# A change to a kernel

A Trainium2 kernel in raw Bass. Each change is traced through the code before it is run; then its result is given, and at the end why.

## The kernel

This version passes the check below. Parts that the changes do not touch are left out, as marked.

~~~python
from contextlib import ExitStack
import concourse.bass as bass
from concourse import mybir
ALU = mybir.AluOpType
ACT = mybir.ActivationFunctionType
AX = mybir.AxisListType
F32 = mybir.dt.float32
BF16 = mybir.dt.bfloat16
I32 = mybir.dt.int32
F16 = mybir.dt.float16
class Steps:
    def __init__(self, engine, semaphore):
        self.engine, self.semaphore, self.base, self.count = engine, semaphore, 0, 0
    def mark(self, instruction):
        instruction.then_inc(self.semaphore, 1)
        self.count += 1
        return self.count
    def wait(self, mark):
        self.engine.wait_ge(self.semaphore, self.base + mark)
def metaformer_block(nc, x, Wq, Wk, Wv, Wp, bp, lif_w, Wg, W1, b1, W2, b2, out):
    T, B, N, C = x.shape
    TB = T * B
    E, _, HID = W1.shape
    HB = HID // 128
    HEADS = 8
    D = C // HEADS
    NPAD = 64
    PAIRS = TB // 2
    LN1_EPS, LN2_EPS, GATE_EPS = 1e-6, 1e-5, 1e-6
    TOK = TB * N
    TILES = TOK // 128
    R = 7
    G = TILES // R
    SB = 8
    BLOCKS = TB // SB
    BC = SB * N
    LAG = 7
    SLOTS = BLOCKS + LAG
    assert C == 128 and TB == 128 and HID % 128 == 0 and TOK % (128 * R) == 0 and N <= NPAD and BC <= 512
    W = R * 128
    CUTS = [(0, 4), (4, R)]
    BT = BLOCKS // T
    Y_PARTS = 7
    Y_PART = N // Y_PARTS
    assert N % Y_PARTS == 0 and Y_PARTS <= SB
    ROWS = 256
    HALVES = ROWS // 128
    CAP = TOK + ROWS
    PIECES = 2 * TOK // ROWS + E - 1
    PIECES += -PIECES % 4
    PAYLOAD = C + 2
    SKIPPED = 2.0 ** 20
    COUNTS = -(-TOK // ROWS)
    assert 2 * TOK % ROWS == 0
    AHEAD = 2
    DEEP = 4
# ... lines 57 to 59 left out
    def norm1_block(g):
        return W * g // BC
    def norm2_block(g):
        return (W * (g + 1) - 1) // BC
    norm1_slot = {g: norm1_block(g) - 3 for g in range(G)}
    norm2_slot = {g: norm2_block(g) + LAG + 1 for g in range(G)}
    END = max(norm2_slot.values()) + 4
    def gate_group(slot, behind):
        return [g for g in range(G) if norm2_slot[g] + behind == slot]
    def ring_items(slot):
        early, late = [], []
        for g in range(G):
            if (norm1_slot[g] + 1 if norm1_slot[g] > -1 else -1) == slot:
                (early if slot < 0 else late).extend([("turn", 0, g, c) for c in range(2)])
        if slot + 1 < BLOCKS:
            early += [("qkv", w, slot + 1, 0) for w in range(3)]
        if 0 <= slot + 1 - LAG < BLOCKS:
            late.insert(0, ("qkv", 3, slot + 1 - LAG, 0))
        for g in gate_group(slot, 1):
            late += [("turn", 1, g, c) for c in range(2)]
        return early, late
    def moves(slot, late):
        t, c = slot // BT - 1, slot % BT
        if not 0 <= t < T:
            return []
        return {(0, True): [(t, 0)], (1, False): [(t, 1)], (1, True): [(t, 2), (t, 3)]}.get((c, late), [])
    def norms(slot):
        return ([(0, g) for g in range(G) if max(norm1_slot[g], -1) == slot]
                + [(1, g) for g in range(G) if norm2_slot[g] == slot])
# ... lines 89 to 96 left out
    with ctx:
        def sb(name, shape, dt=F32):
            return ctx.enter_context(nc.sbuf_tensor(name, shape, dt))
        def sem(name):
            return ctx.enter_context(nc.semaphore(name))
        PS = ctx.enter_context(nc.psum_tensor("PS", [128, 8, 512], F32))
        RING, KVT_BANK, KV_BANK, Y_BANK, GATE_BANK, PERM_BANK = 0, 2, 3, 5, 6, 7
        X = sb("X", [128, TILES, C])
        XD = sb("XD", [128, R, C])
        XN = sb("XN", [128, R, C])
        xT = sb("xT", [128, TOK])
        spikes = [sb(f"spikes{i}", [128, 3, SB, NPAD], BF16) for i in range(2)]
        H = [sb(f"H{i}", [128, 4, SB, N]) for i in range(3)]
        U = sb("U", [128, 4, N])
        VV = sb("VV", [128, 4, N])
        OM = sb("OM", [128, 4, N])
        KVT = [sb(f"KVT{i}", [128, 2, 4, 128], BF16) for i in range(2)]
        KV = [sb(f"KV{i}", [128, 4, 2, 128], BF16) for i in range(2)]
        Y = sb("Y", [128, C, PAIRS], F16)
        HY = sb("HY", [128, N, B])
        VY = sb("VY", [128, N, B])
# ... lines 118 to 143 left out
        XG = [sb(f"XG{i}", [128, R, PAYLOAD]) for i in range(2)]
# ... lines 145 to 148 left out
        chosen = sb("chosen", [128, R + 1, E], BF16)
        before = sb("before", [128, 128], BF16)
        all_ones = sb("all_ones", [128, 128], BF16)
        filled = sb("filled", [128, E])
        place = [sb(f"place{i}", [128, 2, R], I32) for i in range(2)]
# ... lines 154 to 181 left out
        by_expert = nc.dram_tensor("by_expert", (E * CAP + ROWS, PAYLOAD), F32, kind="Internal").ap()
        by_token = nc.dram_tensor("by_token", (2 * TOK, C), F32, kind="Internal").ap()
# ... lines 184 to 217 left out
        res_added = sem("res_added")
        logits_done = sem("logits_done")
        gate_in = sem("gate_in")
        gate_exp = sem("gate_exp")
        logits_used = sem("logits_used")
        chosen_ready = sem("chosen_ready")
        ranked = sem("ranked")
        place_ready = sem("place_ready")
        scattered = [sem(f"scattered{i}") for i in range(2)]
        pieces_ready = sem("pieces_ready")
        padded = sem("padded")
        piece_in = [sem(f"piece_in{i}") for i in range(DEEP)]
        piece_read = sem("piece_read")
# ... lines 231 to 245 left out
        PERM = [(n, min(n + 14, N)) for n in range(0, N, 14)]
        @block.sync
        def _(sp):
# ... lines 249 to 267 left out
            for i in range(2):
                sp.wait_ge(scattered[i], 16 * 2 * R * ((G + 1 - i) // 2))
            with sp.Fori(0, PIECES // DEEP) as i:
                for b in range(DEEP):
# ... lines 272 to 285 left out
        def _(pool):
# ... lines 287 to 290 left out
            pool.memset(Y[:], 0.0).then_inc(consts, 1)
            steps.wait(3)
            one = ones[:, 0, 0:128]
            pool.affine_select(out=identf[:], in_=one, compare_op=ALU.is_equal, fill=0.0, base=0,
# ... lines 295 to 299 left out
            steps.count += 1
            steps.wait(steps.count)
            pool.memset(shift[64:128, 0, :], 0.0).then_inc(consts, 1)
            pool.memset(shift[0:64, 1, :], 0.0).then_inc(consts, 1)
# ... lines 304 to 307 left out
            m = steps.mark(m1)
            steps.wait(m)
            pool.affine_select(out=mask[:], in_=mask[:], compare_op=ALU.is_ge, fill=0.0, base=D - 1,
                               pattern=[[D, HEADS], [0, D]], channel_multiplier=-1).then_inc(consts, 1)
# ... lines 312 to 319 left out
            for table, pattern, channel in ((twice_token, [[256, TILES]], 2), (region, [[CAP, E]], 0),
                                            (counts_at, [[ROWS, COUNTS]], 0), (piece_no, [[1, PIECES]], 0)):
                pool.iota(table[:], pattern=pattern, base=0, channel_multiplier=channel,
                          allow_small_or_imprecise_dtypes=True).then_inc(consts, 1)
            pool.memset(chosen[:], 0.0).then_inc(consts, 1)
            m = steps.mark(pool.memset(pad_rows[:], 0.0))
            steps.wait(m)
            pool.memset(pad_rows[:, :, C:C + 1], SKIPPED).then_inc(consts, 1)
            def normalise(phase, g):
# ... lines 329 to 334 left out
                m = steps.mark(pool.tensor_tensor(XD[:], rows, bc(0), ALU.subtract))
                steps.wait(m)
                if phase == 0:
                    if g:
                        pool.wait_ge(xt_turned, max(norm_rank[0, g - 1] + 1, 1))
                    dst = XN[:]
                else:
                    if g >= 2:
                        pool.wait_ge(scattered[g % 2], 16 * 2 * R * (g // 2))
                        pool.wait_ge(xt_turned, norm_rank[1, g - 2] + 1)
                    m = steps.mark(pool.tensor_copy(XG[g % 2][:, :, C], twice_token[:, R * g:R * g + R]))
                    steps.wait(m)
                    dst = XG[g % 2][:, :, 0:C]
                pool.tensor_tensor(dst, XD[:], bc(5), ALU.mult).then_inc(xn_ready, 1)
            def scatter(g):
                pool.wait_ge(place_ready, 2 * g + 2)
                pool.wait_ge(xn_ready, norm_rank[1, g] + 1)
                for r in range(R):
                    for k in range(2):
                        pool.indirect_dma_start(by_expert, bass.IndirectOffsetOnAxis(
                            ap=place[g % 2][:, k, r:r + 1], axis=0), XG[g % 2][:, r, :], None).then_inc(scattered[g % 2], 16)
            for slot in range(-1, END):
                for x_ in norms(slot):
                    normalise(*x_)
                for g in gate_group(slot, 3):
                    scatter(g)
            last_row = pool.alloc_register("last_row")
# ... lines 362 to 371 left out
        NCONST = 16
        @block.scalar
        def _(act):
# ... lines 375 to 385 left out
            def spread(phase, g):
                act.wait_ge(var_ready, norm_rank[phase, g] + 1)
                cols = slice(R * g, R * g + R)
                nc.scalar.activation(ln[:, phase, 4, cols], ln[:, phase, 3, cols], ACT.Sqrt,
                                     bias=(lneps1, lneps2)[phase][:], scale=1.0 / C).then_inc(std_ready, 1)
            def copy_item(item):
                kind, w, b, c = item
                n = item_rank[item]
                act.wait_ge(ring_done, n + 1)
                bank = PS[:, RING + n % 2, :]
                if kind == "turn":
                    k0, k1 = (R * b + x for x in CUTS[c])
                    nc.scalar.activation(xT[:, 128 * k0:128 * k1], bank[:, 0:128 * (k1 - k0)],
                                         ACT.Copy).then_inc(ring_copied, 1)
                    return
                slot = b + (LAG if w == 3 else 0)
                if slot >= 3:
                    act.wait_ge(block_done, slot - 2)
                dst = H[slot % 3][:, w].rearrange("p s n -> p (s n)")
                src = bank[:, 0:BC]
                if w == 3:
                    nc.scalar.activation(dst, src, ACT.Identity, scale=sg[:, 4:5],
                                         bias=bsg[:, 0:1]).then_inc(ring_copied, 1)
                else:
                    nc.scalar.activation(dst, src, ACT.Copy, scale=sg[:, w:w + 1]).then_inc(ring_copied, 1)
            def copy_kvt(i):
                act.wait_ge(kvt_turned, i + 1)
                if i >= 2:
                    act.wait_ge(kv_done, i - 1)
                nc.scalar.activation(KVT[i % 2][:].rearrange("p w a c -> p (w a c)"), PS[:, KVT_BANK, :].bitcast(BF16),
                                     ACT.Copy).then_inc(kvt_copied, 1)
            def copy_y(i):
                for half in range(2):
                    act.wait_ge(y_done, 2 * i + half + 1)
                    for par in range(2):
                        rows = slice(64 * par, 64 * par + N)
                        src = PS[rows, Y_BANK, :].rearrange("p (i h c) -> p i h c", i=2, h=2)[:, :, par, :]
                        p0 = 4 * i + 2 * half
                        nc.scalar.activation(Y[rows, :, p0:p0 + 2].rearrange("p c i -> p i c"), src,
                                             ACT.Copy, scale=D ** -0.5).then_inc(y_copied, 1)
            def copy_perm(t, c):
                if t and c == 0:
                    act.wait_ge(hy_used, Y_PARTS * t)
                n0, n1 = PERM[c]
                act.wait_ge(perm_done, len(PERM) * t + c + 1)
                k = n1 - n0
                src = PS[:, PERM_BANK, 0:k * B].rearrange("p (n h j) -> p n h j", n=k, h=2)
                dst = HY[:, n0:n1, :].rearrange("p n (j h) -> p n h j", h=2)
                nc.scalar.activation(dst, src, ACT.Copy, scale=sg[:, 3:4]).then_inc(perm_copied, 1)
            def gate_exponents(g):
                act.wait_ge(gate_in, g + 1)
                nc.scalar.activation(gate[:, 1], gate[:, 0], ACT.Exp).then_inc(gate_exp, 1)
                nc.scalar.activation(gate1[:, 2], gate1[:, 1], ACT.Exp).then_inc(gate_exp, 1)
            for slot in range(-1, END):
                if slot < 0:
# ... lines 441 to 448 left out
                if 1 <= slot <= BLOCKS:
                    copy_y(slot - 1)
                for part in moves(slot, True):
                    copy_perm(*part)
                for it in ring[slot][1]:
                    copy_item(it)
                if slot >= 0:
                    for x_ in norms(slot):
                        spread(*x_)
                for g in gate_group(slot, 2):
                    gate_exponents(g)
            def gelu(j, b):
                act.wait_ge(down_done, j + 1)
                act.wait_ge(b1_set, j + 1)
                for hb in range(HB):
                    act.wait_ge(up_done, HB * (j + AHEAD) + hb + 1)
                    nc.scalar.activation(hid[b][:, hb, :], PS[:, hb, 0:ROWS], ACT.Gelu,
                                         bias=b1_now[b][:, hb:hb + 1]).then_inc(gelu_done, 1)
            with act.Fori(0, PIECES // DEEP) as i:
                for b in range(DEEP):
                    gelu(DEEP * i + b, b % 2)
        @block.vector
        def _(v):
# ... lines 472 to 475 left out
            def chain(ins):
                steps.wait(do(ins))
            v.wait_ge(lw_exp, 1)
            chain(v.tensor_scalar(osg[:], sg[:], 1.0, None, ALU.add))
            chain(v.reciprocal(sg[:], osg[:]))
            chain(v.tensor_scalar(osg[:], sg[:], -1.0, 1.0, ALU.mult, ALU.add))
            v.wait_ge(w_in, 16 * 7)
            v.tensor_tensor(bsg[:], bp_c[:], sg[:, 4:5], ALU.mult).then_inc(sg_ready, 1)
            def norm_stats(phase, g):
                steps.wait(row_stats_step[0])
                s = stats[:, R * g:R * g + R, :].rearrange("p n s -> p s n")
                l = ln[:, phase, :, R * g:R * g + R]
                a = do(v.tensor_tensor(l[:, 1, :], s[:, 1, :], s[:, 4, :], ALU.subtract))
                b = do(v.tensor_tensor(l[:, 0, :], s[:, 1, :], s[:, 4, :], ALU.add))
                c = do(v.tensor_tensor(l[:, 2, :], s[:, 2, :], s[:, 5, :], ALU.add))
                steps.wait(c)
                d = do(v.tensor_tensor(l[:, 1, :], l[:, 1, :], l[:, 1, :], ALU.mult))
                chain(v.tensor_scalar(l[:, 0, :], l[:, 0, :], 0.5, None, ALU.mult))
                v.scalar_tensor_tensor(l[:, 3, :], l[:, 1, :], C / 4.0, l[:, 2, :], ALU.mult,
                                       ALU.add).then_inc(var_ready, 1)
            row_stats_step = [0]
            def row_stats(g, rows):
                for k in rows:
                    row_stats_step[0] = do(v.bn_stats(stats[:, R * g + k, :], X[:, R * g + k, :]))
            def fill(slot, st, late):
                for phase, g in norms(slot):
                    if phase == 0 and st < R and not late:
                        if st == 0:
                            v.wait_ge(x_ready, g + 1)
                        row_stats(g, [st])
                    elif phase == 1 and late and st == 2:
                        add_residual(g)
                    elif phase == 1 and late and st > 2:
                        row_stats(g, range(2 * st - 6, min(2 * st - 4, R)))
            def y_part(t, part, stage):
                cols = slice(Y_PART * part, min(Y_PART * part + Y_PART, N))
                rows = lambda a: a[:, cols, :].rearrange("p n b -> p (n b)")
                if stage == 0:
                    v.wait_ge(perm_copied, len(PERM) * (t + 1))
                    y_step[0] = do(v.scalar_tensor_tensor(rows(HY), rows(VY), osg[:, 3:4], rows(HY), ALU.mult,
                                                          ALU.add))
                elif stage == 1:
                    if t >= 2:
                        v.wait_ge(ring_done, item_rank["qkv", 3, BT * (t - 1) - 1, 0] + 1)
                    steps.wait(y_step[0])
                    v.tensor_scalar(rows(ysp[t % 2]), rows(HY), 1.0, None, ALU.is_ge).then_inc(ysp_ready, 1)
                else:
                    v.scalar_tensor_tensor(rows(VY), rows(HY), 1.0, rows(HY), ALU.is_lt, ALU.mult
                                           ).then_inc(hy_used, 1)
            y_step = [0]
            def norm_spread(phase, g):
                l = ln[:, phase, :, R * g:R * g + R]
                v.wait_ge(std_ready, norm_rank[phase, g] + 1)
                v.reciprocal(l[:, 5, :], l[:, 4, :]).then_inc(rstd_ready, 1)
            def add_residual(g):
                v.wait_ge(osp_turned, g + 1)
                rows = X[:, R * g:R * g + R, :].rearrange("p n c -> p (n c)")
                v.wait_ge(xn_ready, norm_rank[0, g] + 1)
                v.tensor_tensor(rows, PS[:, PERM_BANK, :].bitcast(BF16)[:, 0:W], rows,
                                ALU.add).then_inc(res_added, 1)
                v.wait_ge(res_added, g + 1)
            v.wait_ge(w_ready, 1)
# ... lines 538 to 544 left out
            v.sem_inc(rows_ready, AHEAD)
            steps.wait(m)
            do(v.memset(OM[:], 1.0))
            do(v.memset(U[:], 0.0))
            steps.wait(steps.count)
            for w, col in enumerate((0, 1, 2, 4)):
                do(v.tensor_scalar(OM[:, w, :], OM[:, w, :], osg[:, col:col + 1], None, ALU.mult))
            v.memset(VY[:], 0.0).then_inc(wp_split, 1)
            steps.wait(steps.count)
            def mask_kv(i):
                v.wait_ge(kv_done, i + 1)
                if i >= 2:
                    v.wait_ge(y_done, 2 * i - 2)
                src = PS[:, KV_BANK:KV_BANK + 2, :].rearrange("p h (i c) -> p h i c", i=4)
                dst = KV[i % 2][:].rearrange("p i h c -> p h i c")
                mb = mask[:].rearrange("p h d -> p (h d)").unsqueeze(1).to_broadcast([128, 8, 128])
                mb = mb.rearrange("p (h i) c -> p h i c", h=2)
                v.tensor_tensor(dst, src, mb, ALU.mult).then_inc(kv_masked, 1)
            small = PS[:, GATE_BANK, 0:(R + 1) * E].rearrange("p (r e) -> p r e", e=E)
            lg = small[:, 0:R, :]
            rk = rank[:].unsqueeze(1).to_broadcast([128, R, E])
            bc = lambda a: a.unsqueeze(2).to_broadcast([128, R, E])
            def choose(g):
                d, ex, t, hit1, d2, hit2 = (gate[:, k] for k in range(6))
                top, top2, e2, r1, r2, _ = (gate1[:, k] for k in range(6))
                v.wait_ge(logits_done, g + 1)
                chain(v.tensor_reduce(top, lg, AX.X, ALU.max))
                chain(v.tensor_tensor(d, lg, bc(top), ALU.subtract))
                chain(v.scalar_tensor_tensor(t, d, 0.0, rk, ALU.is_ge, ALU.mult))
                chain(v.tensor_reduce(r1, t, AX.X, ALU.max))
                if g >= 2:
                    v.wait_ge(scattered[g % 2], 16 * 2 * R * (g // 2))
                do(v.tensor_copy(XG[g % 2][:, :, C + 1], r1))
                chain(v.tensor_tensor(hit1, t, bc(r1), ALU.is_equal))
                chain(v.scalar_tensor_tensor(d2, hit1, -1e30, d, ALU.mult, ALU.add))
                v.tensor_reduce(top2, d2, AX.X, ALU.max).then_inc(gate_in, 1)
                v.wait_ge(gate_in, g + 1)
                chain(v.tensor_tensor(t, d2, bc(top2), ALU.is_equal))
                chain(v.tensor_tensor(t, t, rk, ALU.mult))
                chain(v.tensor_reduce(r2, t, AX.X, ALU.max))
                chain(v.tensor_tensor(hit2, t, bc(r2), ALU.is_equal))
                v.tensor_tensor(chosen[:, 0:R, :], hit1, hit2, ALU.add).then_inc(chosen_ready, 1)
            def rank_rows(g):
                d, ex, t, hit1, d2, hit2, t2 = (gate[:, k] for k in range(7))
                top, top2, e2, r1, r2, den = (gate1[:, k] for k in range(6))
                share = score[:, R * g:R * g + R, :]
                v.wait_ge(gate_exp, 2 * g + 2)
                a = do(v.tensor_reduce(den, ex, AX.X, ALU.add))
                v.wait_ge(ranked, g + 1)
                b = do(v.tensor_tensor(t, small[:, 0:R, :], filled[:].unsqueeze(1).to_broadcast([128, R, E]),
                                       ALU.add))
                steps.wait(a)
                a = do(v.scalar_tensor_tensor(den, den, GATE_EPS, e2, ALU.mult, ALU.add))
                steps.wait(b)
                do(v.tensor_tensor(filled[:], small[:, R, :], filled[:], ALU.add))
                b = do(v.tensor_tensor(d2, t, hit1, ALU.mult))
                c = do(v.tensor_tensor(t2, t, hit2, ALU.mult))
                steps.wait(a)
                a = do(v.tensor_scalar(den, den, 1.0, None, ALU.add))
                if g >= 2:
                    v.wait_ge(scattered[g % 2], 16 * 2 * R * (g // 2))
                steps.wait(b)
                with nc.allow_low_precision(reason="whole numbers below 2 ** 24"):
                    v.tensor_reduce(place[g % 2][:, 0, :], d2, AX.X, ALU.add).then_inc(place_ready, 1)
                    steps.wait(c)
                    v.tensor_reduce(place[g % 2][:, 1, :], t2, AX.X, ALU.add).then_inc(place_ready, 1)
                steps.wait(a)
                chain(v.reciprocal(share[:, :, 0], den))
                chain(v.tensor_tensor(share[:, :, 1], e2, share[:, :, 0], ALU.mult))
            v.wait_ge(consts, NCONST)
            chain(v.tensor_copy(filled[:], region[:]))
            for slot in range(-1, END):
                if 0 <= slot < SLOTS:
                    lo = 0 if slot < BLOCKS else 3
                    hi = 4 if slot >= LAG else 3
                    h, cur = H[slot % 3], slice(lo, hi)
                    last = ("qkv", 3, slot - LAG, 0) if slot >= LAG else ("qkv", 2, slot, 0)
                    v.wait_ge(ring_copied, item_rank[last] + 1)
                    for st in range(SB):
                        m = do(v.tensor_tensor(h[:, cur, st, :], U[:, cur, :], h[:, cur, st, :],
                                               ALU.add))
                        fill(slot, st, False)
                        y_turn = slot % BT == 2 and 0 < slot // BT <= T and st < Y_PARTS
                        if y_turn:
                            y_part(slot // BT - 1, st, 0)
                        if st == 5 and 1 <= slot <= BLOCKS:
                            mask_kv(slot - 1)
                        steps.wait(m)
                        m = do(v.scalar_tensor_tensor(VV[:, cur, :], h[:, cur, st, :], 1.0,
                                                      h[:, cur, st, :], ALU.is_lt, ALU.mult))
                        if y_turn:
                            y_part(slot // BT - 1, st, 1)
                        steps.wait(m)
                        m = do(v.tensor_tensor(U[:, cur, :], VV[:, cur, :], OM[:, cur, :], ALU.mult))
                        if y_turn:
                            y_part(slot // BT - 1, st, 2)
                        fill(slot, st, True)
                        steps.wait(m)
                    if slot < BLOCKS:
                        if slot >= 2:
                            v.wait_ge(y_done, 2 * (slot - 1))
                        out_s = spikes[slot % 2][:, :, :, 0:N]
                        m = v.tensor_scalar(out_s, h[:, 0:3, :, :], 1.0, None,
                                            ALU.is_ge)
                        m.then_inc(block_done, 1)
                    if slot >= LAG:
                        ob = slot - LAG
                        m = v.tensor_scalar(osp[:, BC * ob:BC * ob + BC],
                                            h[:, 3].rearrange("p s n -> p (s n)"), 1.0, None, ALU.is_ge)
                        m.then_inc(osp_ready, 1)
                        if slot >= BLOCKS:
                            v.wait_ge(osp_ready, ob + 1)
                            v.sem_inc(block_done, 1)
                for phase, g in norms(slot):
                    if not 0 <= slot < SLOTS:
                        if phase == 0:
                            v.wait_ge(x_ready, g + 1)
                        else:
                            add_residual(g)
                        row_stats(g, range(R))
                    norm_stats(phase, g)
                for x_ in norms(slot):
                    norm_spread(*x_)
                for g in gate_group(slot, 3):
                    rank_rows(g)
                for g in gate_group(slot, 2):
                    choose(g)
            spread_to = lambda a, n: a.unsqueeze(1).to_broadcast([128, n, E])
            chain(v.tensor_tensor(count1[:, 0], filled[:], region[:], ALU.subtract))
            chain(v.tensor_tensor(tally[:], counts_at[:].unsqueeze(1).to_broadcast([128, E, COUNTS]),
                                  count1[:, 0].unsqueeze(2).to_broadcast([128, E, COUNTS]), ALU.is_lt))
            chain(v.tensor_reduce(count1[:, 1], tally[:], AX.X, ALU.add))
            chain(v.tensor_tensor(tally[:, :, 0:E], upto[:], spread_to(count1[:, 1], E), ALU.mult))
            chain(v.tensor_reduce(count1[:, 2], tally[:, :, 0:E], AX.X, ALU.add))
            chain(v.tensor_scalar(count1[:, 3], count1[:, 1], -float(ROWS), float(CAP), ALU.mult, ALU.add))
            chain(v.tensor_tensor(passed[:, 0], piece_no[:].unsqueeze(2).to_broadcast([128, PIECES, E]),
                                  spread_to(count1[:, 2], PIECES), ALU.is_ge))
# ... lines 682 to 694 left out
            def expert_of(j):
                return v.value_load(piece_expert[0:1, bass.ds(j, 1)], min_val=0, max_val=E - 1)
            def set_w1(j, b, e):
                v.wait_ge(up_done, HB * (j + 1))
                v.tensor_copy(w_now[b % 2][:, 0, :], W1_s[:].rearrange("p e h -> p (e h)")[:, bass.ds(e * HID, HID)]
                              ).then_inc(w1_set, 1)
            def copy_turned(j, b):
                v.wait_ge(piece_turned, j + 1)
                v.tensor_copy(rows_T[b % 2][:], PS[:, 6 + b % 2, 0:ROWS]).then_inc(piece_copied, 1)
            def set_w2(j, b, e):
                v.wait_ge(down_done, j + 1)
                v.tensor_copy(b1_now[b % 2][:], b1c[:, bass.ds(e * HB, HB)]).then_inc(b1_set, 1)
                v.tensor_copy(w_now[b % 2][:, 1, :],
                              W2_s[:].rearrange("p e b c -> p (e b c)")[:, bass.ds(e * HB * C, HB * C)]
                              ).then_inc(w2_set, 1)
            def set_target(j, b, n):
                v.wait_ge(piece_turned, j + 1)
                if not (isinstance(n, int) and n == 0):
                    v.wait_ge(rows_sent[b], 16 * HALVES * n)
                v.scalar_tensor_tensor(target[b][:], rows_in[b][:, :, C + 1], piece_rank[:, bass.ds(j, 1)],
                                       rows_in[b][:, :, C], ALU.not_equal, ALU.add).then_inc(piece_read, 1)
            def add_b2(j, b):
                e = expert_of(j)
                v.wait_ge(down_done, AHEAD + j + 1)
                b2_e = b2b[:].rearrange("p e c -> p (e c)")[:, bass.ds(e * C, C)]
                v.tensor_tensor(rows_out[b], PS[:, 4 + b % 2, 0:ROWS].rearrange("p (a c) -> p a c", a=HALVES),
                                b2_e.unsqueeze(1).to_broadcast([128, HALVES, C]), ALU.add).then_inc(rows_ready, 1)
            def set_up(j, b, n):
                e = expert_of(j)
                set_w1(j, b, e)
                copy_turned(j, b)
                set_w2(j, b, e)
                set_target(j, b, n)
            def next_piece(j, b, n):
                b2, n2 = (b + AHEAD) % DEEP, n + (b + AHEAD) // DEEP
                e = expert_of(j + AHEAD)
                set_w1(j + AHEAD, b2, e)
                copy_turned(j + AHEAD, b2)
                add_b2(j, b)
                set_w2(j + AHEAD, b2, e)
                set_target(j + AHEAD, b2, n2)
# ... lines 736 to 746 left out
            for g in range(G):
                v.wait_ge(shares_in[g], 16)
                for k in range(2):
# ... lines 750 to 755 left out
                    if k == 0:
                        steps.wait(steps.count)
                m.then_inc(out_ready, 1)
        @block.tensor
        def _(pe):
# ... lines 761 to 766 left out
            def ring_item(item):
                kind, w, b, c = item
                n = item_rank[item]
                bank = PS[:, RING + n % 2, :]
                if n >= 2:
                    pe.wait_ge(ring_copied, n - 1)
                if kind == "turn":
                    k0, k1 = CUTS[c]
                    src = XG[b % 2] if w else XN
                    pe.wait_ge(xn_ready, norm_rank[w, b] + 1)
                    for r in range(k0, k1):
                        m = pe.transpose(bank[:, (r - k0) * 128:(r - k0) * 128 + 128], src[:, r, 0:C], identf[:])
                    m.then_inc(ring_done, 1)
                    if c:
                        pe.wait_ge(ring_done, n + 1)
                        pe.sem_inc(xt_turned, 1)
                elif w < 3:
                    g = (BC * (b + 1) - 1) // W
                    pe.wait_ge(ring_copied, item_rank["turn", 0, g, 1] + 1)
                    pe.matmul(bank[:, 0:BC], wT[:, w, :], xT[:, BC * b:BC * b + BC], start=True,
                              stop=True).then_inc(ring_done, 1)
                else:
                    t = b // BT
                    pe.wait_ge(ysp_ready, Y_PARTS * (t + 1))
                    src = ysp[t % 2][:, :, SB * (b % BT):SB * (b % BT) + SB].rearrange("p n b -> p b n")
                    for part in range(3):
                        m = pe.matmul(bank[:, 0:BC].rearrange("p (b n) -> p b n", n=N), wpT[:, part, :], src, start=(part == 0), stop=(part == 2))
                    m.then_inc(ring_done, 1)
            def pair(w, p):
                p *= 2
                return spikes[p // SB % 2][:, w, p % SB:p % SB + 2, :].rearrange("p h n -> p (h n)")
            def turn_kv(i):
                pe.wait_ge(block_done, i + 1)
                if i:
                    pe.wait_ge(kvt_copied, i)
                bank = PS[:, KVT_BANK, :].bitcast(BF16)
                for w in range(2):
                    for a in range(4):
                        k = (w * 4 + a) * 128
                        m = pe.transpose(bank[:, k:k + 128], pair(1 + w, 4 * i + a), identb[:])
                m.then_inc(kvt_turned, 1)
            def key_value(i):
                pe.wait_ge(kvt_copied, i + 1)
                if i:
                    pe.wait_ge(kv_masked, i)
                for a in range(4):
                    for par in range(2):
                        rows = slice(64 * par, 64 * par + N)
                        m = pe.matmul(PS[:, KV_BANK + par, a * 128:a * 128 + 128], KVT[i % 2][rows, 0, a, :],
                                      KVT[i % 2][rows, 1, a, :], start=True, stop=True)
                m.then_inc(kv_done, 1)
            def query(i):
                pe.wait_ge(kv_masked, i + 1)
                for half in range(2):
                    if 2 * i + half:
                        pe.wait_ge(y_copied, 2 * (2 * i + half))
                    for a in range(2):
                        m = pe.matmul(PS[:, Y_BANK, a * 256:a * 256 + 256], pair(0, 4 * i + 2 * half + a),
                                      KV[i % 2][:, 2 * half + a, :, :].rearrange("p h c -> p (h c)"), start=True,
                                      stop=True)
                    m.then_inc(y_done, 1)
            perm_bank_users = [0, 0]
            def permute(t, c):
                pe.wait_ge(y_copied, 4 * BT * (t + 1))
                if perm_bank_users[0]:
                    pe.wait_ge(perm_copied, perm_bank_users[0])
                if perm_bank_users[1]:
                    pe.wait_ge(res_added, perm_bank_users[1])
                perm_bank_users[0] += 1
                n0, n1 = PERM[c]
                for n in range(n0, n1):
                    chans = range(128 * n // N, (128 * n + 127) // N + 1)
                    for par in range(2):
                        col = ((n - n0) * 2 + par) * (B // 2)
                        for ch in chans:
                            s = N * ch - 128 * n
                            m = pe.matmul(PS[:, PERM_BANK, col:col + B // 2], shift[:, par, 127 - s:255 - s],
                                          Y[:, ch, t * B // 2:(t + 1) * B // 2], start=(ch == chans[0]),
                                          stop=(ch == chans[-1]))
                m.then_inc(perm_done, 1)
            def turn_out(g):
                pe.wait_ge(osp_ready, norm2_block(g) + 1)
                if perm_bank_users[0]:
                    pe.wait_ge(perm_copied, perm_bank_users[0])
                if perm_bank_users[1]:
                    pe.wait_ge(res_added, perm_bank_users[1])
                perm_bank_users[1] += 1
                for r in range(R):
                    k = R * g + r
                    m = pe.transpose(PS[:, PERM_BANK, :].bitcast(BF16)[:, r * 128:r * 128 + 128],
                                     osp[:, k * 128:k * 128 + 128], identb[:])
                m.then_inc(osp_turned, 1)
            small = PS[:, GATE_BANK, 0:(R + 1) * E].rearrange("p (r e) -> p r e", e=E)
            def logits(g):
                pe.wait_ge(ring_copied, item_rank["turn", 1, g, 1] + 1)
                if g:
                    pe.wait_ge(place_ready, 2 * g)
                for r in range(R):
                    n = R * g + r
                    m = pe.matmul(small[:, r, :], xT[:, n * 128:n * 128 + 128], Wg_s[:], start=True, stop=True)
                m.then_inc(logits_done, 1)
            def count_before(g):
                pe.wait_ge(chosen_ready, g + 1)
                pe.matmul(small, before[:], chosen[:], start=True, stop=False)
                for r in range(R):
                    m = pe.matmul(small[:, r + 1:R + 1, :], all_ones[:],
                                  chosen[:, r:r + 1, :].to_broadcast([128, R - r, E]), start=False, stop=(r == R - 1))
                m.then_inc(ranked, 1)
            pe.sem_inc(up_done, AHEAD * HB)
            pe.sem_inc(down_done, AHEAD)
            pe.wait_ge(wp_split, 1)
            for slot in range(-1, END):
# ... lines 879 to 888 left out
                    key_value(slot - 1)
                    query(slot - 1)
                for part in moves(slot, True):
                    permute(*part)
                for it in ring[slot][1]:
                    ring_item(it)
                for g in gate_group(slot, 3):
                    count_before(g)
                for g in gate_group(slot, 1):
                    logits(g)
            pe.wait_ge(ffn_in, 16 * 4)
            pe.wait_ge(ring_copied, len(item_rank))
            pe.transpose(PS[:, 1, 0:E * HB], b1r[:], identf[0:E * HB, 0:E * HB]).then_inc(w_turned, 1)
            def turn_piece(j, b, n):
                pe.wait_ge(piece_in[b], 16 * (n + 1))
                for a in range(HALVES):
                    m = pe.transpose(PS[:, 6 + b % 2, a * 128:a * 128 + 128], rows_in[b][:, a, 0:C], identf[:])
                m.then_inc(piece_turned, 1)
            def up(j, b, after_first=True):
                pe.wait_ge(w1_set, j + 1)
                pe.wait_ge(piece_copied, j + 1)
                for hb in range(HB):
                    if after_first:
                        pe.wait_ge(gelu_done, HB * (j - 1) + hb + 1)
                    pe.matmul(PS[:, hb, 0:ROWS], w_now[b % 2][:, 0, hb * 128:hb * 128 + 128],
                              rows_T[b % 2][:], start=True, stop=True).then_inc(up_done, 1)
            def down(j, b):
                pe.wait_ge(w2_set, j + 1)
                pe.wait_ge(rows_ready, j + 1)
                pe.wait_ge(gelu_done, HB * (j + 1))
                for a in range(HALVES):
                    for hb in range(HB):
                        m = pe.matmul(PS[:, 4 + b % 2, a * 128:a * 128 + 128], hid[b % 2][:, hb, a * 128:a * 128 + 128],
                                      w_now[b % 2][:, 1, hb * C:hb * C + C], start=(hb == 0), stop=(hb == HB - 1))
                m.then_inc(down_done, 1)
# ... lines 924 to 926 left out
            def next_products(j, b, n):
                turn_piece(j + AHEAD, (b + AHEAD) % DEEP, n + (b + AHEAD) // DEEP)
                up(j + 1, (b + 1) % DEEP)
                down(j, b)
# ... lines 931 to 938 left out
_INS = ["x", "L0_conv_Wq", "L0_conv_Wk", "L0_conv_Wv", "L0_conv_Wp", "L0_conv_bp", "lif_w", "L0_ffn_Wg",
        "L0_ffn_W1", "L0_ffn_b1", "L0_ffn_W2", "L0_ffn_b2"]
def kernel(**inputs):
# ... lines 942 to 949 left out
    for name in _INS:
        a = np.ascontiguousarray(inputs[name])
        arrays[f"in_{name}"] = a
        args.append(nc.dram_tensor(f"in_{name}", a.shape, mb.dt.from_np(a.dtype), kind="ExternalInput").ap())
    out = nc.dram_tensor("out", inputs["x"].shape, mb.dt.float32, kind="ExternalOutput").ap()
# ... lines 955 to 958 left out
~~~

## The check

Each version is built for the chip and then run in the instruction-level simulator with its race detector on. The run must end, and the outputs must be finite and agree with the reference within bounds. A version can fail by a data race, a semaphore race, a deadlock, NaN or inf, wrong values, a read of memory that it has not written, or a refusal by the build. The simulator fills memory that was never written with NaN and refuses most reads of bytes that still belong to an earlier tile.

## Change 1, to the kernel above

~~~diff
--- before.py
+++ after.py
@@ -40,6 +40,7 @@
     W = R * 128
     CUTS = [(0, 4), (4, R)]
     BT = BLOCKS // T
+    CHOOSE_FROM = 11
     Y_PARTS = 7
     Y_PART = N // Y_PARTS
     assert N % Y_PARTS == 0 and Y_PARTS <= SB
@@ -221,6 +222,8 @@
         gate_exp = sem("gate_exp")
         logits_used = sem("logits_used")
         chosen_ready = sem("chosen_ready")
+        first_ready = sem("first_ready")
+        filled_ready = sem("filled_ready")
         ranked = sem("ranked")
         place_ready = sem("place_ready")
         scattered = [sem(f"scattered{i}") for i in range(2)]
@@ -348,6 +351,7 @@
                 pool.tensor_tensor(dst, XD[:], bc(5), ALU.mult).then_inc(xn_ready, 1)
             def scatter(g):
                 pool.wait_ge(place_ready, 2 * g + 2)
+                pool.wait_ge(first_ready, g + 1)
                 pool.wait_ge(xn_ready, norm_rank[1, g] + 1)
                 for r in range(R):
                     for k in range(2):
@@ -452,11 +456,11 @@
                     copy_perm(*part)
                 for it in ring[slot][1]:
                     copy_item(it)
+                for g in gate_group(slot, 2):
+                    gate_exponents(g)
                 if slot >= 0:
                     for x_ in norms(slot):
                         spread(*x_)
-                for g in gate_group(slot, 2):
-                    gate_exponents(g)
             def gelu(j, b):
                 act.wait_ge(down_done, j + 1)
                 act.wait_ge(b1_set, j + 1)
@@ -564,53 +568,98 @@
             lg = small[:, 0:R, :]
             rk = rank[:].unsqueeze(1).to_broadcast([128, R, E])
             bc = lambda a: a.unsqueeze(2).to_broadcast([128, R, E])
-            def choose(g):
+            gate_mark = {}
+            def choose(g, stage):
                 d, ex, t, hit1, d2, hit2 = (gate[:, k] for k in range(6))
                 top, top2, e2, r1, r2, _ = (gate1[:, k] for k in range(6))
-                v.wait_ge(logits_done, g + 1)
-                chain(v.tensor_reduce(top, lg, AX.X, ALU.max))
-                chain(v.tensor_tensor(d, lg, bc(top), ALU.subtract))
-                chain(v.scalar_tensor_tensor(t, d, 0.0, rk, ALU.is_ge, ALU.mult))
-                chain(v.tensor_reduce(r1, t, AX.X, ALU.max))
-                if g >= 2:
-                    v.wait_ge(scattered[g % 2], 16 * 2 * R * (g // 2))
-                do(v.tensor_copy(XG[g % 2][:, :, C + 1], r1))
-                chain(v.tensor_tensor(hit1, t, bc(r1), ALU.is_equal))
-                chain(v.scalar_tensor_tensor(d2, hit1, -1e30, d, ALU.mult, ALU.add))
-                v.tensor_reduce(top2, d2, AX.X, ALU.max).then_inc(gate_in, 1)
-                v.wait_ge(gate_in, g + 1)
-                chain(v.tensor_tensor(t, d2, bc(top2), ALU.is_equal))
-                chain(v.tensor_tensor(t, t, rk, ALU.mult))
-                chain(v.tensor_reduce(r2, t, AX.X, ALU.max))
-                chain(v.tensor_tensor(hit2, t, bc(r2), ALU.is_equal))
-                v.tensor_tensor(chosen[:, 0:R, :], hit1, hit2, ALU.add).then_inc(chosen_ready, 1)
-            def rank_rows(g):
+                after = lambda *names: steps.wait(max(gate_mark[n] for n in names))
+                if stage == 0:
+                    v.wait_ge(logits_done, g + 1)
+                    gate_mark["top"] = do(v.tensor_reduce(top, lg, AX.X, ALU.max))
+                elif stage == 1:
+                    after("top")
+                    gate_mark["d"] = do(v.tensor_tensor(d, lg, bc(top), ALU.subtract))
+                elif stage == 2:
+                    after("d")
+                    gate_mark["t"] = do(v.scalar_tensor_tensor(t, d, 0.0, rk, ALU.is_ge, ALU.mult))
+                elif stage == 3:
+                    after("t")
+                    gate_mark["r1"] = do(v.tensor_reduce(r1, t, AX.X, ALU.max))
+                elif stage == 4:
+                    after("r1")
+                    gate_mark["hit1"] = do(v.tensor_tensor(hit1, t, bc(r1), ALU.is_equal))
+                elif stage == 5:
+                    after("hit1")
+                    gate_mark["d2"] = do(v.scalar_tensor_tensor(d2, hit1, -1e30, d, ALU.mult, ALU.add))
+                elif stage == 6:
+                    after("d2")
+                    v.tensor_reduce(top2, d2, AX.X, ALU.max).then_inc(gate_in, 1)
+                elif stage == 7:
+                    v.wait_ge(gate_in, g + 1)
+                    gate_mark["t"] = do(v.tensor_tensor(t, d2, bc(top2), ALU.is_equal))
+                elif stage == 8:
+                    after("t")
+                    gate_mark["t"] = do(v.tensor_tensor(t, t, rk, ALU.mult))
+                elif stage == 9:
+                    after("t")
+                    gate_mark["r2"] = do(v.tensor_reduce(r2, t, AX.X, ALU.max))
+                elif stage == 10:
+                    after("r2")
+                    gate_mark["hit2"] = do(v.tensor_tensor(hit2, t, bc(r2), ALU.is_equal))
+                elif stage == 11:
+                    after("hit2")
+                    v.tensor_tensor(chosen[:, 0:R, :], hit1, hit2, ALU.add).then_inc(chosen_ready, 1)
+                elif stage == 12:
+                    if g >= 2:
+                        v.wait_ge(scattered[g % 2], 16 * 2 * R * (g // 2))
+                    v.tensor_copy(XG[g % 2][:, :, C + 1], r1).then_inc(first_ready, 1)
+            def rank_rows(g, stage):
                 d, ex, t, hit1, d2, hit2, t2 = (gate[:, k] for k in range(7))
                 top, top2, e2, r1, r2, den = (gate1[:, k] for k in range(6))
                 share = score[:, R * g:R * g + R, :]
-                v.wait_ge(gate_exp, 2 * g + 2)
-                a = do(v.tensor_reduce(den, ex, AX.X, ALU.add))
-                v.wait_ge(ranked, g + 1)
-                b = do(v.tensor_tensor(t, small[:, 0:R, :], filled[:].unsqueeze(1).to_broadcast([128, R, E]),
-                                       ALU.add))
-                steps.wait(a)
-                a = do(v.scalar_tensor_tensor(den, den, GATE_EPS, e2, ALU.mult, ALU.add))
-                steps.wait(b)
-                do(v.tensor_tensor(filled[:], small[:, R, :], filled[:], ALU.add))
-                b = do(v.tensor_tensor(d2, t, hit1, ALU.mult))
-                c = do(v.tensor_tensor(t2, t, hit2, ALU.mult))
-                steps.wait(a)
-                a = do(v.tensor_scalar(den, den, 1.0, None, ALU.add))
-                if g >= 2:
-                    v.wait_ge(scattered[g % 2], 16 * 2 * R * (g // 2))
-                steps.wait(b)
-                with nc.allow_low_precision(reason="whole numbers below 2 ** 24"):
-                    v.tensor_reduce(place[g % 2][:, 0, :], d2, AX.X, ALU.add).then_inc(place_ready, 1)
-                    steps.wait(c)
-                    v.tensor_reduce(place[g % 2][:, 1, :], t2, AX.X, ALU.add).then_inc(place_ready, 1)
-                steps.wait(a)
-                chain(v.reciprocal(share[:, :, 0], den))
-                chain(v.tensor_tensor(share[:, :, 1], e2, share[:, :, 0], ALU.mult))
+                after = lambda *names: steps.wait(max(gate_mark[n] for n in names))
+                if stage == 0:
+                    v.wait_ge(ranked, g + 1)
+                    gate_mark["place"] = do(v.tensor_tensor(
+                        t, small[:, 0:R, :], filled[:].unsqueeze(1).to_broadcast([128, R, E]), ALU.add))
+                elif stage == 1:
+                    after("place")
+                    gate_mark["at1"] = do(v.tensor_tensor(d2, t, hit1, ALU.mult))
+                elif stage == 2:
+                    gate_mark["at2"] = do(v.tensor_tensor(t2, t, hit2, ALU.mult))
+                elif stage == 3:
+                    if g >= 2:
+                        v.wait_ge(scattered[g % 2], 16 * 2 * R * (g // 2))
+                    after("at1")
+                    with nc.allow_low_precision(reason="whole numbers below 2 ** 24"):
+                        v.tensor_reduce(place[g % 2][:, 0, :], d2, AX.X, ALU.add).then_inc(place_ready, 1)
+                elif stage == 4:
+                    after("at2")
+                    with nc.allow_low_precision(reason="whole numbers below 2 ** 24"):
+                        v.tensor_reduce(place[g % 2][:, 1, :], t2, AX.X, ALU.add).then_inc(place_ready, 1)
+                elif stage == 5:
+                    v.tensor_tensor(filled[:], small[:, R, :], filled[:], ALU.add).then_inc(filled_ready, 1)
+                elif stage == 6:
+                    v.wait_ge(filled_ready, g + 1)
+                    v.wait_ge(gate_exp, 2 * g + 2)
+                    gate_mark["sum"] = do(v.tensor_reduce(den, ex, AX.X, ALU.add))
+                elif stage == 7:
+                    after("sum")
+                    gate_mark["den"] = do(v.scalar_tensor_tensor(den, den, GATE_EPS, e2, ALU.mult, ALU.add))
+                elif stage == 8:
+                    after("den")
+                    gate_mark["den"] = do(v.tensor_scalar(den, den, 1.0, None, ALU.add))
+                elif stage == 9:
+                    after("den")
+                    gate_mark["share"] = do(v.reciprocal(share[:, :, 0], den))
+                elif stage == 10:
+                    after("share")
+                    gate_mark["share"] = do(v.tensor_tensor(share[:, :, 1], e2, share[:, :, 0], ALU.mult))
+            def gate_stage(slot, point):
+                for g in gate_group(slot, 3):
+                    rank_rows(g, point)
+                for g in gate_group(slot, 2):
+                    choose(g, point - CHOOSE_FROM)
             v.wait_ge(consts, NCONST)
             chain(v.tensor_copy(filled[:], region[:]))
             for slot in range(-1, END):
@@ -625,6 +674,7 @@
                                                ALU.add))
                         fill(slot, st, False)
                         y_turn = slot % BT == 2 and 0 < slot // BT <= T and st < Y_PARTS
+                        gate_stage(slot, 3 * st)
                         if y_turn:
                             y_part(slot // BT - 1, st, 0)
                         if st == 5 and 1 <= slot <= BLOCKS:
@@ -632,10 +682,12 @@
                         steps.wait(m)
                         m = do(v.scalar_tensor_tensor(VV[:, cur, :], h[:, cur, st, :], 1.0,
                                                       h[:, cur, st, :], ALU.is_lt, ALU.mult))
+                        gate_stage(slot, 3 * st + 1)
                         if y_turn:
                             y_part(slot // BT - 1, st, 1)
                         steps.wait(m)
                         m = do(v.tensor_tensor(U[:, cur, :], VV[:, cur, :], OM[:, cur, :], ALU.mult))
+                        gate_stage(slot, 3 * st + 2)
                         if y_turn:
                             y_part(slot // BT - 1, st, 2)
                         fill(slot, st, True)
@@ -665,10 +717,9 @@
                     norm_stats(phase, g)
                 for x_ in norms(slot):
                     norm_spread(*x_)
-                for g in gate_group(slot, 3):
-                    rank_rows(g)
-                for g in gate_group(slot, 2):
-                    choose(g)
+                if not 0 <= slot < SLOTS:
+                    for point in range(3 * SB):
+                        gate_stage(slot, point)
             spread_to = lambda a, n: a.unsqueeze(1).to_broadcast([128, n, E])
             chain(v.tensor_tensor(count1[:, 0], filled[:], region[:], ALU.subtract))
             chain(v.tensor_tensor(tally[:], counts_at[:].unsqueeze(1).to_broadcast([128, E, COUNTS]),
@@ -860,7 +911,7 @@
             def logits(g):
                 pe.wait_ge(ring_copied, item_rank["turn", 1, g, 1] + 1)
                 if g:
-                    pe.wait_ge(place_ready, 2 * g)
+                    pe.wait_ge(filled_ready, g)
                 for r in range(R):
                     n = R * g + r
                     m = pe.matmul(small[:, r, :], xT[:, n * 128:n * 128 + 128], Wg_s[:], start=True, stop=True)
@@ -892,10 +943,10 @@
                     permute(*part)
                 for it in ring[slot][1]:
                     ring_item(it)
-                for g in gate_group(slot, 3):
-                    count_before(g)
                 for g in gate_group(slot, 1):
                     logits(g)
+                for g in gate_group(slot, 2):
+                    count_before(g)
             pe.wait_ge(ffn_in, 16 * 4)
             pe.wait_ge(ring_copied, len(item_rank))
             pe.transpose(PS[:, 1, 0:E * HB], b1r[:], identf[0:E * HB, 0:E * HB]).then_inc(w_turned, 1)
~~~

### Trace

1. Hunks in order.
 - a: constant `CHOOSE_FROM = 11`.
 - b: semaphores `first_ready`, `filled_ready`.
 - c: pool `scatter` adds a wait on `first_ready`.
 - d: scalar moves `gate_exponents` ahead of `spread` within a slot.
 - e: `choose` and `rank_rows` become staged, with marks in `gate_mark`; buffers `gate`, `gate1`, `XG[..., C+1]`, `chosen`, `place`, `filled`, `score`; PSUM bank 6.
 - f: three `gate_stage` calls per `st` in the main vector loop.
 - g: the old calls after `norm_spread` become a loop of 24 points, run only outside `0 <= slot < SLOTS`.
 - h: `logits` waits on `filled_ready`, not `place_ready`.
 - i: tensor runs `count_before` at group offset 2 instead of 3, after `logits`.

2. Sizes. TB=128 and SB=8, so BLOCKS=16, LAG=7, SLOTS=23. N is not printed, but `moves` issues permute parts 0 to 3 while `y_part` waits for `len(PERM) * (t + 1)`. So len(PERM)=4, N lies in 43..56, and N % 7 == 0 gives N=49 or 56. Take N=49: BC=392, W=896, TILES=49, G=7. `norm2_block` = 895//392=2, 1791//392=4, then 6, 9, 11, 13, 15. `norm2_slot` = 10, 12, 14, 17, 19, 21, 23; END=27, so slots run from -1 to 26.
 Offset 1 falls on slots 11, 13, 15, 18, 20, 22, 24. Offset 2 falls on 12, 14, 16, 19, 21, 23, 25. Offset 3 falls on 13, 15, 17, 20, 22, 24, 26.

3. Stage coverage (e, f). There are 24 points. `rank_rows` uses 0..10; `choose` uses 11..23, stages 0..12. Every stage has a point. Offsets 2 and 3 never share a slot, so the marks of two groups do not interleave.

4. Data hazards in `choose`. Is each operand finished before it is read? Stages 1 to 5 wait on top, d, t, r1 and hit1; stage 6 waits on d2; stage 7 waits `gate_in` for top2; stage 11 waits hit2, a later mark than hit1's. Stage 12 reads `r1`, whose mark was waited for at stage 4. The steps count is monotone, so each wait covers older marks. The `XG[..., C+1]` write follows the `scattered` wait and is published by `first_ready`, which `scatter` now awaits. Transposes read `0:C` only, so they do not meet it.

5. Data hazards in `rank_rows`. Stage 5 overwrites `filled`, which stage 0 read; stage 1's `after("place")` waited for that read. The next group's stage 0 reads `filled` after stage 6's wait on `filled_ready`. The closing `count1` subtraction is behind the same wait. `den`, `e2` and `share` go through marks; a later ACT rewrite of `e2` needs the next `gate_in`, issued after waits on later marks. This closes.

6. PSUM bank 6. `logits(g+1)` writes `small` after `filled_ready >= g+1`. Stage 5 is the last vector read of `small`, and stage 0's read was waited for in stage 1. `count_before(g)` writes after `chosen_ready`, by which time stage 1's read of `lg` has been waited for through d. Vector reads `small` only behind `logits_done` or `ranked`. No collision appears.

7. Does `count_before` at offset 2 stall the tensor queue? At slot 12 the tensor engine waits for `chosen_ready` 1, set at vector point 22 (st=7) of slot 12. Before that point vector needs `mask_kv(11)` at st=5, and `key_value(11)` stands ahead of `count_before` in the tensor stream. `add_residual(1)` at st=2 needs `turn_out(1)`, whose call site is in left-out lines. The visible part shows no inversion at slot 12, nor at 14, whose `y_part` needs permutes of slots 12 and 13. At slot 13, `logits(1)` waits for `filled_ready` 1, set at point 5, ahead of `mask_kv(12)`.

8. Scalar order (d) inside the main loop. Scalar at slot 12 runs `gate_exponents(0)` (wait `gate_in >= 1`) and then `spread(1, 1)`. Vector at slot 12 reaches choose stage 6 at point 17, inside the `st` loop, and only afterwards runs `norm_stats` and `norm_spread`. Both streams have gate first, spread second. The same holds at slots 14, 19 and 21, each with a phase-1 norm or gate group inside SLOTS.

9. Is that order also matched outside SLOTS? Slot 23 fails `0 <= slot < SLOTS`. `norms(23)` is [(1, 6)], since norm2_slot[6]=23. `gate_group(23, 2)` is [5], since norm2_slot[5]+2=23. Both are present in one slot.
 Vector at slot 23: `add_residual(6)`, `row_stats`, `norm_stats(1, 6)`, then `norm_spread(1, 6)`, whose line is `v.wait_ge(std_ready, norm_rank[phase, g] + 1)`. Only after it comes `for point in range(3 * SB): gate_stage(slot, point)`, where point 17 runs stage 6 of `choose(5)` and raises `gate_in` to 6.
 Scalar at slot 23: `gate_exponents(5)` first, with `act.wait_ge(gate_in, g + 1)`, that is 6. Only after it comes `spread(1, 6)`, whose activation raises `std_ready`.

10. Could either semaphore be satisfied otherwise? `gate_in` is incremented only in stage 6, once per group; after groups 0 to 4 (slots 12, 14, 16, 19, 21) it stands at 5. `std_ready` is incremented only in `spread`, once per norm. (1, 6) has the highest slot of all norms, and the definition of `norm_rank` is not printed; as a rank over the 14 norms it makes the target 14 against 13 reached. In the printed lines nothing else increments them. Vector waits for scalar's `spread`, scalar waits for vector's `choose`; each stands in front of the other's release in its own in-order stream. The Trainium skill says each engine has its own instruction stream and that they meet only through semaphores, so neither wait can be passed over.

11. Does N=56 escape? Then G=8 and BC=448, W/BC=2, so norm2_block = 1, 3, ..., 13, 15 and the last two norm2_slots are again 21 and 23. The same slot 23 arises.

12. Was it free of this before? The old scalar ran `spread` before `gate_exponents`, and the old vector ran `norm_spread` before `choose`; the orders agreed at slot 23. The change flipped scalar for all slots but vector only for slots 0 to 22.

13. Weighing. Hazards in the staged code close, and no earlier failure was found at slots 12 to 22. The circular wait at slot 23 does not depend on timing. The forecast is that the run stops with vector at `std_ready` and scalar at `gate_in`, and tensor and pool then stall behind them.

Verdict before the run: it deadlocks (chance of passing: 3 in 100).

### Result

The version deadlocked.

~~~text
DeadlockException: Deadlock detected!
simulate(): machine quiescent with 42 timeline(s) still parked — deadlock:
  core 0 I-1275: parked on SemWait { wait: SyncWait { sync_type: semaphore, id: 141, ant_name: Some("gate_in"), wait_mode: sem_ge_imm, wait_value: Some(6), wait_reg: None }, receive_overhead_ns: 8 }
  core 0 I-3332: parked on SemWait { wait: SyncWait { sync_type: semaphore, id: 120, ant_name: Some("std_ready"), wait_mode: sem_ge_imm, wait_value: Some(14), wait_reg: None }, receive_overhead_ns: 7 }
[cut]
~~~

## Trying a fix

Step 9 found this: I-1275 is scalar's `gate_in` wait for 6, I-3332 vector's `std_ready` wait for 14; the message is cut afterwards. Vector must run its out-of-range `gate_stage` loop before `norm_spread`, matching both scalar's new order and vector's own order inside the main loop.

~~~diff
--- before.py
+++ after.py
@@ -716,9 +716,9 @@
                         row_stats(g, range(R))
                     norm_stats(phase, g)
-                for x_ in norms(slot):
-                    norm_spread(*x_)
                 if not 0 <= slot < SLOTS:
                     for point in range(3 * SB):
                         gate_stage(slot, point)
+                for x_ in norms(slot):
+                    norm_spread(*x_)
             spread_to = lambda a, n: a.unsqueeze(1).to_broadcast([128, n, E])
             chain(v.tensor_tensor(count1[:, 0], filled[:], region[:], ALU.subtract))
~~~

At slot 23 vector now raises `gate_in` to 6 before it waits for `std_ready` 14, so scalar passes `gate_exponents(5)` and reaches `spread(1, 6)`. The moved stages need `logits(5)` from slot 22 and the scatter of group 3 from slot 20, neither behind the delayed spread. No semaphore count changes. The remaining risk is a hidden ordering fault in the staged tail at slots 24 to 26, where the printed waits appear satisfiable. Chance of passing: 90 in 100.

The patched version passed the check.

The run confirms that both engines get through slot 23 and that no other fault stopped the staged tail at slots 24 to 26; the patched version was not run on a chip. It cures the fault: vector's loop only moves ahead of `norm_spread`, with no new wait, and the staged gate work is kept. The early `count_before` and the `filled_ready` wait passed only together with the other hunks. No other printed place shows the same slip. The "must" before the run is too strong: by the printed lines, leaving vector as it was and putting scalar's `spread` back ahead of `gate_exponents` would also break the cycle, since nothing vector does before `norm_stats` in a slot waits for that slot's `gate_exp`. That version was not run.

## Why change 1 failed

The rule comes from the Trainium skill's architecture page and the code: each engine runs its own instruction stream, and the streams meet only through semaphores. Two engines that each wait for the other's later step can therefore never go on. Before the change the orders agreed: scalar ran `spread` before `gate_exponents`, and vector ran `norm_spread` before `choose`. A chip would hang too, since neither stream can pass its wait.

The trace in hindsight. Steps 9 and 10 decided it. Step 10 took `norm_rank` as a rank over 14 norms although its definition is left out; the 14 in the message bears that out and settles G=7, N=49, so step 11's other size is not run. Step 7 left `turn_out`'s call site open and took permutes at slots 12 and 13, which presumes BT=4, though T is not printed; the patched version keeps those tensor lines and passed, so they stop no simulator run.

To carry over. When a change swaps two cross-engine steps on one engine, look for a slot where both steps fall together, and check there, in every branch of the slot loop and in the tail slots outside the main range, that the two engines do not each wait for a step that the other has placed behind its own wait. The same order on both engines is one way to ensure this; a different order is harmless where one of the two engines does not wait for the other before its own release.
